# Graph message passing with gated node update and top-k routed feed-forward

A Trainium2 kernel in raw Bass, and a series of changes to it. Each change is traced through the code, then its result is given.

Edges are packed into 128-edge tiles paired with 128-node blocks, and nodes are normalised and projected into `feat_in_table` and `node_f` before the main loop. The main loop handles G = 4 pairs per group: Vector builds selection matrices and index lists, PE multiplies with them into PSUM, ACT evacuates `mix` and `out_rows`, and Pool gathers rows and scatter-adds into `a_out_tables`. Seven of the loop's buffers alternate by group parity h, and every crossing between engines is ordered by counting semaphores such as `gidx_ready`, `in_psum`, `gathered[u]` and `scattered[u]`. After `main_done` a per-block pass computes the gated update and the second normalisation, a 32-round bitwise search finds the routing threshold, and two matmul layers give the final output.

## The inputs

The reference program's inputs, by name, type and shape:

~~~text
x: float32 [6250, 256]
src: int32 [200000]
dst: int32 [200000]
edge_weight: float32 [200000]
edge_weight_n2: float32 [200000]
L0_gnn_gamma: float32 [256]
L0_gnn_beta: float32 [256]
L0_gnn_W_in: float32 [256, 256]
L0_gnn_b_in: float32 [256]
L0_gnn_W_out: float32 [256, 256]
L0_gnn_b_out: float32 [256]
L0_gnn_W_x2i: float32 [512, 512]
L0_gnn_b_x2i: float32 [512]
L0_gnn_W_h2h: float32 [256, 512]
L0_ffn_attention_mask: float32 [8, 1, 1, 512]
L0_ffn_wr: float32 [256, 1]
L0_ffn_br: float32 [1]
L0_ffn_w1: float32 [256, 1024]
L0_ffn_b1: float32 [1024]
L0_ffn_w2: float32 [1024, 256]
L0_ffn_b2: float32 [256]
~~~

## The kernel

This version passes the check below.

~~~python
import numpy as np
import concourse.bass as bass
from concourse import mybir
from contextlib import ExitStack
P = 128
EPS = 1e-5
def gnn_ffn(nc, x, src, dst, iw, ow, gamma, beta, w_in, b_in, w_out, b_out, w_x2i, b_x2i, w_h2h,
            wr, br, w1, b1, w2, b2, out):
    f32, bf16, i32 = mybir.dt.float32, mybir.dt.bfloat16, mybir.dt.int32
    ALU, ACT, AX = mybir.AluOpType, mybir.ActivationFunctionType, mybir.AxisListType
    NODES, D = x.shape
    EDGES = src.shape[0]
    H = w1.shape[1]
    NB = -(-NODES // P)
    LAST = NODES - (NB - 1) * P
    NPAD = NB * P
    TILES = -(-EDGES // P)
    FULL = EDGES // P
    TAIL = EDGES - FULL * P
    G = 4
    GROUPS = -(-(TILES + NB - 1) // G)
    GROUPS += GROUPS % 2
    EC = -(-(GROUPS * G + G) // P)
    NT = EC * P
    CF, REST = FULL // P, FULL % P
    assert EC == CF + 1 and TILES < NT
    TOPK = max(1, NODES // 2) - 1
    XC = 7
    NX = NB // XC
    assert NX * XC == NB and D == 2 * P
    HC = H // P
    records = nc.dram_tensor("edge_records", [NT, 4 * P], f32, kind="Internal").ap()
    feat_in_table = nc.dram_tensor("feat_in_table", [NPAD, D], f32, kind="Internal").ap()
    a_out_tables = [nc.dram_tensor(f"a_out_table{k}", [NPAD + P, D], f32, kind="Internal").ap() for k in range(G)]
    block_list = nc.dram_tensor("pair_blocks", [NT], i32, kind="Internal").ap()
    with ExitStack() as ctx:
        def sem(name):
            return ctx.enter_context(nc.semaphore(name))
        node_h = ctx.enter_context(nc.sbuf_tensor("node_h", [P, NB, D], f32))
        node_f = ctx.enter_context(nc.sbuf_tensor("node_f", [P, NB, D], f32))
        node_a = ctx.enter_context(nc.sbuf_tensor("node_a", [P, NB, D], f32))
        WORK = 15400
        work = ctx.enter_context(nc.sbuf_tensor("work", [P, WORK], f32))
        banks = [ctx.enter_context(nc.psum_tensor(f"bank{i}", [P, 512], f32)) for i in range(8)]
        class Cut:
            def __init__(self, tensor, words, at=0):
                self.tensor, self.words, self.at = tensor, words, at
            def take(self, n):
                a = self.tensor[:, self.at:self.at + n]
                self.at += n
                assert self.at <= self.words, self.at
                return a
        fixed = Cut(work, WORK)
        ident = fixed.take(P)
        ones = fixed.take(P)
        lower = fixed.take(P)
        number = fixed.take(NT // P)
        spare_row = fixed.take(1)
        col_b = fixed.take(P // 2).bitcast(bf16)
        flags = fixed.take(4)
        WORDS_FIXED = fixed.at
        cut = Cut(work, WORK, WORDS_FIXED)
        pair_src = cut.take(NT)
        pair_iw = cut.take(NT)
        pair_ow = cut.take(NT)
        pair_dloc = cut.take(NT // 2).bitcast(bf16)
        pair_block = cut.take(NT).bitcast(i32)
        ring_at = cut.at
        hot = [cut.take(G * P).rearrange("p (u n) -> p u n", u=G) for _ in range(2)]
        hot_iw = [cut.take(G * P).rearrange("p (u n) -> p u n", u=G) for _ in range(2)]
        same_ow = [cut.take(G * P).rearrange("p (u n) -> p u n", u=G) for _ in range(2)]
        eq = cut.take(G * P).rearrange("p (u n) -> p u n", u=G)
        mix = cut.take(G * P).rearrange("p (u n) -> p u n", u=G)
        rows = [cut.take(D) for _ in range(G)]
        out_rows = [cut.take(G * D) for _ in range(2)]
        gather_idx = [cut.take(G).bitcast(i32) for _ in range(2)]
        scatter_idx = [cut.take(G).bitcast(i32) for _ in range(2)]
        earlier = [cut.take(G) for _ in range(2)]
        spare = cut.take(G)
        pre = Cut(work, WORK, ring_at)
        w_io = pre.take(2 * 2 * D).rearrange("p (k n) -> p k n", k=2)
        b_io = pre.take(2 * D)
        gamma_b = pre.take(D)
        beta_b = pre.take(D)
        mean_b = pre.take(D)
        scale_b = pre.take(D)
        tmp_b = pre.take(D)
        sq = [pre.take(D) for _ in range(2)]
        hT = [pre.take(D).rearrange("p (k n) -> p k n", k=2) for _ in range(2)]
        fi_stage = [pre.take(D) for _ in range(2)]
        assert pre.at <= WORK
        stats = node_a[:, 0:2, :].rearrange("p a b -> p (a b)")[:, 0:NB * 6].rearrange("p (t s) -> p t s", t=NB)
        mv = node_a[:, 2, 0:NB * 2].rearrange("p (t s) -> p t s", t=NB)
        rstd = node_a[:, 3, 0:NB]
        edge = Cut(node_f[:, :, :].rearrange("p t d -> p (t d)"), NB * D)
        src_i = edge.take(NT).bitcast(i32).rearrange("p (c e) -> p c e", e=P)
        dst_i = edge.take(NT).bitcast(i32).rearrange("p (c e) -> p c e", e=P)
        iw_f = edge.take(NT).rearrange("p (c e) -> p c e", e=P)
        ow_f = edge.take(NT).rearrange("p (c e) -> p c e", e=P)
        keys = edge.take(NT)
        diag = edge.take(NT).rearrange("p (c e) -> p c e", e=P)
        junk = edge.take(NT)
        key_i = edge.take(EC).bitcast(i32)
        key_f = edge.take(EC)
        tile_f = edge.take(EC)
        tile_i = edge.take(EC).bitcast(i32)
        blk_f = edge.take(EC)
        blk_i = edge.take(EC).bitcast(i32)
        blk_off = edge.take(EC)
        edge2 = Cut(node_a[:, :, :].rearrange("p t d -> p (t d)"), NB * D, 4 * D)
        rec = edge2.take(EC * 4 * P).rearrange("p (c e f) -> p c e f", c=EC, f=4)
        const_ready = sem("const_ready")
        const_dep = sem("const_dep")
        pads_ready = sem("pads_ready")
        edges_in = sem("edges_in")
        x_in = sem("x_in")
        x_pad = sem("x_pad")
        params_in = sem("params_in")
        rec_int = sem("rec_int")
        rec_flt = sem("rec_flt")
        rec_saved = sem("rec_saved")
        diag_ready = sem("diag_ready")
        keys_row = sem("keys_row")
        dve = sem("dve")
        tiles_known = sem("tiles_known")
        blocks_known = sem("blocks_known")
        block_saved = sem("block_saved")
        block_row = sem("block_row")
        rec_back = sem("rec_back")
        dloc_ready = sem("dloc_ready")
        recT = sem("recT")
        rec_done = sem("rec_done")
        node_a_free = sem("node_a_free")
        node_a_zero = sem("node_a_zero")
        tables_zero = sem("tables_zero")
        var_ready = sem("var_ready")
        std_ready = sem("std_ready")
        xhat_ready = sem("xhat_ready")
        colsum = sem("colsum")
        centered = sem("centered")
        sq_ready = sem("sq_ready")
        sq_used = sem("sq_used")
        cvar_ready = sem("cvar_ready")
        cstd_ready = sem("cstd_ready")
        h_ready = sem("h_ready")
        hT_psum = sem("hT_psum")
        hT_ready = sem("hT_ready")
        feat_psum = sem("feat_psum")
        feat_ready = sem("feat_ready")
        fi_saved = [sem(f"fi_saved{i}") for i in range(2)]
        diag_done = sem("diag_done")
        bcast_done = sem("bcast_done")
        sel_done = sem("sel_done")
        sel_own = sem("sel_own")
        gidx_ready = sem("gidx_ready")
        sidx_ready = sem("sidx_ready")
        idx_own = sem("idx_own")
        issued = sem("issued")
        post_own = sem("post_own")
        mix_psum = sem("mix_psum")
        mix_ready = sem("mix_ready")
        out_psum = sem("out_psum")
        out_ready = sem("out_ready")
        in_psum = sem("in_psum")
        in_added = sem("in_added")
        gathered = [sem(f"gathered{u}") for u in range(G)]
        scattered = [sem(f"scattered{u}") for u in range(G)]
        post = Cut(work, WORK, WORDS_FIXED)
        wx = post.take(4 * 2 * D).rearrange("p (k n) -> p k n", k=4)
        wh = post.take(2 * 2 * D).rearrange("p (k n) -> p k n", k=2)
        w1_s = post.take(2 * H).rearrange("p (k n) -> p k n", k=2)
        w2_s = post.take(HC * D).rearrange("p (k n) -> p k n", k=HC)
        bx_b = post.take(2 * D)
        b2_b = post.take(D)
        wr_b = post.take(D)
        br_b = post.take(1)
        b1_c = post.take(HC)
        w_all = post.take(NB)
        small = post.take(NB * 8).rearrange("p (k t) -> p k t", k=8)
        minus_half = post.take(1)
        st6 = [post.take(6) for _ in range(2)]
        mv2 = [post.take(2) for _ in range(2)]
        rs2 = [post.take(1) for _ in range(2)]
        upper = post.take(P)
        u32s = post.take(8).bitcast(i32)
        cnts = post.take(2)
        acc_t = post.take(G * D).rearrange("p (k d) -> p k d", k=G)
        x_t = post.take(D)
        ao = post.take(D)
        aT = post.take(6 * P).rearrange("p (k n) -> p k n", k=6)
        gates = post.take(2 * D)
        th = post.take(2 * D)
        x1 = post.take(D)
        xn = post.take(D)
        assert post.at <= WORK, post.at
        ffn = Cut(node_h[:, :, :].rearrange("p t d -> p (t d)"), NB * D)
        hid = [ffn.take(HC * 512).rearrange("p (k n) -> p k n", k=HC) for _ in range(2)]
        y_t = [ffn.take(D) for _ in range(2)]
        o_t = [ffn.take(D) for _ in range(2)]
        main_done = sem("main_done")
        post_w = sem("post_w")
        acc_in_s = sem("acc_in_s")
        acc_used = sem("acc_used")
        xr_in = sem("xr_in")
        pool_sum = sem("pool_sum")
        ao_ready = sem("ao_ready")
        trans6 = sem("trans6")
        aT_ready = sem("aT_ready")
        gate_psum = sem("gate_psum")
        gate_in = sem("gate_in")
        gate_out = sem("gate_out")
        var2 = sem("var2")
        rs2_ready = sem("rs2_ready")
        xn_ready = sem("xn_ready")
        xnT_psum = sem("xnT_psum")
        xnT_ready = sem("xnT_ready")
        pconst = sem("pconst")
        pconst_dep = sem("pconst_dep")
        w_done = sem("w_done")
        w_padded = sem("w_padded")
        cnt_ready = sem("cnt_ready")
        tot_ready = sem("tot_ready")
        hid_psum = sem("hid_psum")
        hid_ready = sem("hid_ready")
        y_psum = sem("y_psum")
        y_taken = sem("y_taken")
        o_ready = sem("o_ready")
        o_saved = [sem(f"o_saved{i}") for i in range(2)]
        THRESH_ROUNDS = 32
        FG = -(-NB // 4)
        nblk = [min(4, NB - 4 * g) for g in range(FG)]
        block = ctx.enter_context(nc.Block())
        @block.sync
        def _(sp):
            sp.wait_ge(pads_ready, 4)
            for a, s in ((src, src_i), (dst, dst_i), (iw, iw_f), (ow, ow_f)):
                sp.dma_start(s[:, 0:CF, :], a[0:CF * P * P].rearrange("(c q e) -> q c e", q=P, e=P)).then_inc(edges_in, 16)
                sp.dma_start(s[0:REST, CF, :], a[CF * P * P:FULL * P].rearrange("(q e) -> q e", e=P)).then_inc(edges_in, 16)
                sp.dma_start(s[REST:REST + 1, CF, 0:TAIL], a[FULL * P:EDGES].rearrange("(q e) -> q e", q=1)).then_inc(edges_in, 16)
            sp.wait_ge(x_pad, 1)
            whole = x[0:(NB - 1) * P, :].rearrange("(t p) d -> p t d", p=P)
            for c in range(NX):
                n = min(XC, NB - 1 - c * XC)
                sp.dma_start(node_h[:, c * XC:c * XC + n, :], whole[:, c * XC:c * XC + n, :]).then_inc(x_in, 16)
            sp.dma_start(node_h[0:LAST, NB - 1, :], x[(NB - 1) * P:NODES, :]).then_inc(x_in, 16)
            sp.wait_ge(rec_int, 2)
            sp.wait_ge(rec_flt, 2)
            sp.dma_start(records.rearrange("(c q) f -> q c f", q=P), rec.rearrange("p c e f -> p c (e f)")).then_inc(rec_saved, 16)
            sp.wait_ge(blocks_known, 1)
            with nc.allow_non_contiguous_dma(reason="one word per pair"):
                sp.dma_start(block_list.rearrange("(c q) -> q c", q=P), blk_i).then_inc(block_saved, 16)
            sp.wait_ge(block_saved, 16)
            sp.dma_start(pair_block[0:1, :], block_list.rearrange("(a n) -> a n", a=1)).then_inc(block_row, 16)
            sp.wait_ge(node_a_zero, 1)
            for t in a_out_tables:
                sp.dma_start(t[0:NPAD, :].rearrange("(t p) d -> p t d", p=P), node_a[:, :, :]).then_inc(tables_zero, 16)
                sp.dma_start(t[NPAD:NPAD + P, :], node_a[:, 0, :]).then_inc(tables_zero, 16)
            for t in range(NB):
                sp.wait_ge(feat_ready, t + 1)
                sp.dma_start(feat_in_table[t * P:(t + 1) * P, :], fi_stage[t % 2]).then_inc(fi_saved[t % 2], 16)
            sp.wait_ge(main_done, 3)
            sp.dma_start(wx, w_x2i.rearrange("(k p) n -> p k n", p=P)).then_inc(post_w, 16)
            sp.dma_start(wh, w_h2h.rearrange("(k p) n -> p k n", p=P)).then_inc(post_w, 16)
            sp.dma_start(w1_s, w1.rearrange("(k p) n -> p k n", p=P)).then_inc(post_w, 16)
            sp.dma_start(w2_s, w2.rearrange("(k p) n -> p k n", p=P)).then_inc(post_w, 16)
            sp.dma_start(bx_b, b_x2i.partition_broadcast(P)).then_inc(post_w, 16)
            sp.dma_start(b2_b, b2.partition_broadcast(P)).then_inc(post_w, 16)
            sp.dma_start(wr_b, wr.rearrange("d o -> (o d)").partition_broadcast(P)).then_inc(post_w, 16)
            sp.dma_start(br_b, br.partition_broadcast(P)).then_inc(post_w, 16)
            with nc.allow_non_contiguous_dma(reason="b1 by hidden unit"):
                sp.dma_start(b1_c, b1.rearrange("(k p) -> p k", p=P)).then_inc(post_w, 16)
            for t in range(NB):
                n = P if t < NB - 1 else LAST
                if t:
                    sp.wait_ge(acc_used, 2 * t)
                for k in range(G):
                    sp.dma_start(acc_t[:, k, :], a_out_tables[k][t * P:(t + 1) * P, :]).then_inc(acc_in_s, 16)
                sp.dma_start(x_t[0:n, :], x[t * P:t * P + n, :]).then_inc(xr_in, 16)
            for t in range(NB):
                n = P if t < NB - 1 else LAST
                sp.wait_ge(o_ready, t + 1)
                sp.dma_start(out[t * P:t * P + n, :], o_t[t % 2][0:n, :]).then_inc(o_saved[t % 2], 16)
            sp.wait_ge(o_saved[0], 16 * ((NB + 1) // 2))
            sp.wait_ge(o_saved[1], 16 * (NB // 2))
        @block.gpsimd
        def _(pool):
            pool.memset(src_i[:, CF, :], 0).then_inc(pads_ready, 1)
            pool.memset(dst_i[:, CF, :], NPAD - 1).then_inc(pads_ready, 1)
            pool.memset(iw_f[:, CF, :], 0.0).then_inc(pads_ready, 1)
            pool.memset(ow_f[:, CF, :], 0.0).then_inc(pads_ready, 1)
            pool.memset(node_h[:, NB - 1, :], 0.0).then_inc(x_pad, 1)
            pool.memset(ident, 0.0).then_inc(const_dep, 1)
            pool.memset(lower, 1.0).then_inc(const_dep, 1)
            pool.memset(ones, 1.0).then_inc(const_ready, 1)
            pool.iota(number, pattern=[[P, EC]], base=0, channel_multiplier=1,
                      allow_small_or_imprecise_dtypes=True).then_inc(const_ready, 1)
            pool.iota(spare_row, pattern=[[0, 1]], base=NPAD, channel_multiplier=1,
                      allow_small_or_imprecise_dtypes=True).then_inc(const_ready, 1)
            pool.iota(col_b, pattern=[[1, P]], base=0, channel_multiplier=0,
                      allow_small_or_imprecise_dtypes=True).then_inc(const_ready, 1)
            pool.wait_ge(const_dep, 2)
            pool.affine_select(out=ident, in_=ident, pattern=[[-1, P]], compare_op=ALU.not_equal, fill=1.0,
                               base=0, channel_multiplier=1).then_inc(const_ready, 1)
            pool.affine_select(out=lower, in_=lower, pattern=[[-1, P]], compare_op=ALU.is_gt, fill=0.0,
                               base=0, channel_multiplier=1).then_inc(const_ready, 1)
            pool.wait_ge(tiles_known, 1)
            pool.wait_ge(rec_saved, 16)
            for c in range(EC):
                pool.indirect_dma_start(rec[:, c, :, :].rearrange("p e f -> p (e f)"), None, records,
                                        bass.IndirectOffsetOnAxis(tile_i[:, c:c + 1], 0)).then_inc(rec_back, 16)
            pool.wait_ge(node_a_free, 1)
            pool.memset(node_a[:, :, :], 0.0).then_inc(node_a_zero, 1)
            pool.wait_ge(tables_zero, 32 * G)
            pool.wait_ge(fi_saved[0], 16 * ((NB + 1) // 2))
            pool.wait_ge(fi_saved[1], 16 * (NB // 2))
            def gather(g, h, u, first):
                pool.wait_ge(gidx_ready, g + 1)
                if not first:
                    pool.wait_ge(in_psum, G * (g - 1) + u + 1)
                pool.sem_inc(issued, 1)
                pool.indirect_dma_start(rows[u], None, feat_in_table,
                                        bass.IndirectOffsetOnAxis(gather_idx[h][:, u:u + 1], 0)).then_inc(gathered[u], 16)
            def scatter(g, h, u, first):
                pool.wait_ge(sidx_ready, g + 1)
                pool.wait_ge(out_ready, G * g + u + 1)
                if not first:
                    pool.wait_ge(scattered[u], 16 * g)
                pool.sem_inc(issued, 1)
                pool.indirect_dma_start(a_out_tables[u], bass.IndirectOffsetOnAxis(scatter_idx[h][:, u:u + 1], 0),
                                        out_rows[h][:, u * D:(u + 1) * D], None, compute_op=ALU.add).then_inc(scattered[u], 16)
            def turn_of(g, h, first):
                for u in range(G):
                    gather(g, h, u, False)
                    scatter(g - 1, 1 - h, u, first)
            for u in range(G):
                gather(0, 0, u, True)
            turn_of(1, 1, True)
            with pool.Fori(1, GROUPS // 2) as turn:
                for h in range(2):
                    turn_of(turn * 2 + h, h, False)
            for u in range(G):
                scatter(GROUPS - 1, 1, u, False)
            for u in range(G):
                pool.wait_ge(scattered[u], 16 * GROUPS)
            pool.memset(flags[:, 2:3], 0.0).then_inc(main_done, 1)
            pool.wait_ge(main_done, 3)
            pool.memset(upper, 1.0).then_inc(pconst_dep, 1)
            pool.memset(minus_half, -0.5).then_inc(pconst_dep, 1)
            pool.wait_ge(pconst_dep, 2)
            pool.affine_select(out=upper, in_=upper, pattern=[[1, P]], compare_op=ALU.is_gt, fill=0.0,
                               base=0, channel_multiplier=-1).then_inc(pconst, 1)
            for t in range(NB):
                pool.wait_ge(acc_in_s, 16 * G * (t + 1))
                pool.tensor_tensor(out=acc_t[:, 0, :], in0=acc_t[:, 0, :], in1=acc_t[:, 1, :], op=ALU.add).then_inc(pool_sum, 1)
                pool.tensor_tensor(out=acc_t[:, 2, :], in0=acc_t[:, 2, :], in1=acc_t[:, 3, :], op=ALU.add).then_inc(pool_sum, 1)
                pool.wait_ge(var2, t + 1)
                pool.tensor_tensor(out=rs2[t % 2], in0=mv2[t % 2][:, 1:2], in1=minus_half, op=ALU.pow).then_inc(rs2_ready, 1)
            pool.wait_ge(w_done, 1)
            pool.affine_select(out=w_all, in_=w_all, pattern=[[-P, NB]], compare_op=ALU.is_ge, fill=-3.0e38,
                               base=NODES - 1, channel_multiplier=-1).then_inc(w_padded, 1)
        @block.scalar
        def _(act):
            with nc.allow_non_contiguous_dma(reason="parameters"):
                act.dma_start(w_io[:, :, 0:D], w_in.rearrange("(k p) n -> p k n", p=P)).then_inc(params_in, 16)
                act.dma_start(w_io[:, :, D:2 * D], w_out.rearrange("(k p) n -> p k n", p=P)).then_inc(params_in, 16)
                act.dma_start(b_io[:, 0:D], b_in.partition_broadcast(P)).then_inc(params_in, 16)
                act.dma_start(b_io[:, D:2 * D], b_out.partition_broadcast(P)).then_inc(params_in, 16)
                act.dma_start(gamma_b, gamma.partition_broadcast(P)).then_inc(params_in, 16)
                act.dma_start(beta_b, beta.partition_broadcast(P)).then_inc(params_in, 16)
            act.wait_ge(edges_in, 16 * 12)
            nc.scalar.activation(rec[:, :, :, 2], iw_f, ACT.Copy).then_inc(rec_flt, 1)
            nc.scalar.activation(rec[:, :, :, 3], ow_f, ACT.Copy).then_inc(rec_flt, 1)
            for c in range(EC):
                act.wait_ge(recT, c + 1)
                b = banks[4 + c % 4]
                s = slice(c * P, (c + 1) * P)
                nc.scalar.activation(pair_src[:, s], b[:, 0:P], ACT.Copy)
                nc.scalar.activation(pair_dloc[:, s], b[:, P:2 * P], ACT.Copy)
                nc.scalar.activation(pair_iw[:, s], b[:, 2 * P:3 * P], ACT.Copy)
                nc.scalar.activation(pair_ow[:, s], b[:, 3 * P:4 * P], ACT.Copy).then_inc(rec_done, 1)
            act.wait_ge(var_ready, 1)
            nc.scalar.activation(rstd, rstd, ACT.Sqrt).then_inc(std_ready, 1)
            for t in range(NB):
                act.wait_ge(centered, t // XC + 1)
                if t >= 2:
                    act.wait_ge(sq_used, t - 1)
                nc.scalar.activation(sq[t % 2], node_h[:, t, :], ACT.Square).then_inc(sq_ready, 1)
            act.wait_ge(cvar_ready, 1)
            nc.scalar.activation(tmp_b, tmp_b, ACT.Sqrt).then_inc(cstd_ready, 1)
            for t in range(NB):
                act.wait_ge(hT_psum, t + 1)
                if t >= 2:
                    act.wait_ge(feat_psum, t - 1)
                nc.scalar.activation(hT[t % 2], banks[t % 2][:, 0:D].rearrange("p (k n) -> p k n", k=2),
                                     ACT.Copy).then_inc(hT_ready, 1)
            def group(g, h, first):
                act.wait_ge(mix_psum, g + 1)
                if not first:
                    act.wait_ge(out_psum, G * g)
                nc.scalar.activation(mix, banks[1][:, :].rearrange("p (u n) -> p u n", u=G), ACT.Copy).then_inc(mix_ready, 1)
                for u in range(0, G, 2):
                    act.wait_ge(out_psum, G * g + u + 2)
                    if first is False:
                        act.wait_ge(scattered[u], 16 * (g - 1))
                        act.wait_ge(scattered[u + 1], 16 * (g - 1))
                    nc.scalar.activation(out_rows[h][:, u * D:(u + 2) * D], banks[2 + u // 2][:, :],
                                         ACT.Copy).then_inc(out_ready, 2)
            group(0, 0, True)
            group(1, 1, None)
            with act.Fori(1, GROUPS // 2) as turn:
                for h in range(2):
                    group(turn * 2 + h, h, False)
            for t in range(NB):
                act.wait_ge(trans6, t + 1)
                if t:
                    act.wait_ge(gate_psum, t)
                nc.scalar.activation(aT[:, 0:4, :], banks[0][:, :].rearrange("p (k n) -> p k n", k=4), ACT.Copy)
                nc.scalar.activation(aT[:, 4:6, :], banks[1][:, 0:2 * P].rearrange("p (k n) -> p k n", k=2),
                                     ACT.Copy).then_inc(aT_ready, 1)
                act.wait_ge(gate_in, t + 1)
                nc.scalar.activation(th[:, 0:D], gates[:, 0:D], ACT.Tanh, scale=0.5)
                nc.scalar.activation(th[:, D:2 * D], gates[:, D:2 * D], ACT.Tanh).then_inc(gate_out, 1)
                act.wait_ge(xnT_psum, t + 1)
                nc.scalar.activation(node_a[:, t, :], banks[3][:, 0:D], ACT.Copy).then_inc(xnT_ready, 1)
            k = 0
            for g in range(FG):
                n = nblk[g] * P
                for c in range(HC):
                    act.wait_ge(hid_psum, k + 1)
                    if g >= 2 and c == 0:
                        act.wait_ge(y_psum, 4 * (g - 1))
                    nc.scalar.activation(hid[g % 2][:, c, 0:n], banks[4 + k % 2][:, 0:n], ACT.Gelu_apprx_tanh,
                                         bias=b1_c[:, c:c + 1]).then_inc(hid_ready, 1)
                    k += 1
        @block.vector
        def _(v):
            chain = [0]
            def own(ins):
                chain[0] += 1
                ins.then_inc(dve, 1)
                v.wait_ge(dve, chain[0])
            v.wait_ge(edges_in, 16 * 12)
            nc.vector.tensor_copy(rec[:, :, :, 0], src_i).then_inc(rec_int, 1)
            nc.vector.tensor_copy(rec[:, :, :, 1], dst_i).then_inc(rec_int, 1)
            own(nc.vector.tensor_scalar(key_i, dst_i[:, :, 0], 7, None, ALU.logical_shift_right))
            v.wait_ge(const_ready, 6)
            own(nc.vector.tensor_tensor(key_f, key_i, number, ALU.add))
            own(nc.vector.memset(key_f[0:1, 0:1], 0.0))
            nc.vector.tensor_tensor(diag, ident.unsqueeze(1).to_broadcast([P, EC, P]),
                                    key_f.unsqueeze(2).to_broadcast([P, EC, P]), ALU.mult).then_inc(diag_ready, 1)
            v.wait_ge(keys_row, 1)
            for b in range(4):
                n = min(512, NT - 512 * b)
                ins = nc.vector.tensor_copy(keys[:, 512 * b:512 * b + n], banks[b][:, 0:n])
            own(ins)
            for c in range(EC):
                own(nc.vector.tensor_scalar(junk, keys, number[:, c:c + 1], 0.0, ALU.is_le, ALU.add,
                                            accum_out=tile_f[:, c:c + 1]))
            own(nc.vector.tensor_scalar(tile_f, tile_f, -1.0, None, ALU.add))
            nc.vector.tensor_copy(tile_i, tile_f).then_inc(tiles_known, 1)
            own(nc.vector.tensor_tensor(blk_f, number, tile_f, ALU.subtract))
            nc.vector.tensor_copy(blk_i, blk_f).then_inc(blocks_known, 1)
            own(nc.vector.tensor_scalar(blk_off, blk_f, float(P), None, ALU.mult))
            v.wait_ge(rec_back, 16 * EC)
            nc.vector.tensor_tensor(rec[:, :, :, 1], rec[:, :, :, 1], blk_off.unsqueeze(2).to_broadcast([P, EC, P]),
                                    ALU.subtract).then_inc(dloc_ready, 1)
            v.wait_ge(x_in, 16 * (NX + 1))
            for t in range(NB):
                ins = nc.vector.bn_stats(stats[:, t, :], node_h[:, t, :])
            own(ins)
            for t in range(NB):
                ins = nc.vector.bn_aggr(mv[:, t, :], stats[:, t, :])
            own(ins)
            nc.vector.tensor_scalar(rstd, mv[:, :, 1], EPS, None, ALU.add).then_inc(var_ready, 1)
            v.wait_ge(std_ready, 1)
            own(nc.vector.reciprocal(rstd, rstd))
            for t in range(NB):
                nc.vector.tensor_scalar(node_h[:, t, :], node_h[:, t, :], mv[:, t, 0:1], rstd[:, t:t + 1],
                                        ALU.subtract, ALU.mult).then_inc(xhat_ready, 1)
            v.wait_ge(params_in, 16 * 6)
            v.wait_ge(colsum, 1)
            own(nc.vector.tensor_scalar(mean_b, banks[0][:, 0:D], 1.0 / NODES, None, ALU.mult))
            v.wait_ge(xhat_ready, NB)
            for c in range(NX):
                s = node_h[:, c * XC:(c + 1) * XC, :]
                nc.vector.tensor_tensor(s, s, mean_b.unsqueeze(1).to_broadcast([P, XC, D]),
                                        ALU.subtract).then_inc(centered, 1)
            v.wait_ge(colsum, 2)
            nc.vector.tensor_scalar(tmp_b, banks[1][:, 0:D], 1.0 / NODES, EPS, ALU.mult, ALU.add).then_inc(cvar_ready, 1)
            v.wait_ge(cstd_ready, 1)
            own(nc.vector.reciprocal(scale_b, tmp_b))
            own(nc.vector.tensor_tensor(scale_b, scale_b, gamma_b, ALU.mult))
            v.wait_ge(sq_ready, NB)
            for c in range(NX):
                s = node_h[:, c * XC:(c + 1) * XC, :]
                own(nc.vector.tensor_tensor(s, s, scale_b.unsqueeze(1).to_broadcast([P, XC, D]), ALU.mult))
                nc.vector.tensor_tensor(s, s, beta_b.unsqueeze(1).to_broadcast([P, XC, D]),
                                        ALU.add).then_inc(h_ready, 1)
            v.wait_ge(rec_done, EC)
            nc.vector.memset(flags[:, 0:1], 0.0).then_inc(node_a_free, 1)
            for t in range(NB):
                v.wait_ge(feat_psum, t + 1)
                b = banks[2 + t % 2]
                if t >= 2:
                    v.wait_ge(fi_saved[t % 2], 16 * (t // 2))
                nc.vector.tensor_tensor(node_f[:, t, :], b[:, D:2 * D], b_io[:, D:2 * D], ALU.add)
                nc.vector.tensor_tensor(fi_stage[t % 2], b[:, 0:D], b_io[:, 0:D], ALU.add).then_inc(feat_ready, 1)
            v.wait_ge(fi_saved[0], 16 * ((NB + 1) // 2))
            v.wait_ge(fi_saved[1], 16 * (NB // 2))
            v.wait_ge(node_a_zero, 1)
            def cols(a, g):
                return a[:, bass.ds(g * G, G)]
            def wide(a):
                return a.unsqueeze(2).to_broadcast([P, G, P])
            def rows4(a):
                return a.unsqueeze(1).to_broadcast([P, G, P])
            def spread(g, first):
                if not first:
                    v.wait_ge(sel_own, 4 * g)
                nc.vector.tensor_tensor(eq, rows4(ident), wide(cols(pair_src, g)), ALU.mult).then_inc(diag_done, 1)
            def select(g, h, first):
                if not first:
                    v.wait_ge(in_psum, G * (g - 1))
                nc.vector.tensor_scalar(gather_idx[h], cols(pair_src, g), 0.0, None, ALU.add).then_inc(gidx_ready, 1)
                nc.vector.tensor_tensor(hot[h], rows4(col_b), wide(cols(pair_dloc, g)), ALU.is_equal).then_inc(sel_own, 1)
                v.wait_ge(bcast_done, g + 1)
                nc.vector.tensor_tensor(eq, banks[0][:, :].rearrange("p (u n) -> p u n", u=G), wide(cols(pair_src, g)),
                                        ALU.is_equal).then_inc(sel_own, 1)
                v.wait_ge(sel_own, 4 * g + 2)
                nc.vector.tensor_tensor(hot_iw[h], hot[h], wide(cols(pair_iw, g)), ALU.mult)
                nc.vector.tensor_tensor(same_ow[h], eq, wide(cols(pair_ow, g)), ALU.mult).then_inc(sel_done, 1)
                v.wait_ge(sel_done, g + 1)
                nc.vector.tensor_tensor(eq, eq, rows4(lower), ALU.mult).then_inc(sel_own, 1)
                v.wait_ge(sel_own, 4 * g + 3)
                nc.vector.tensor_reduce(earlier[h], eq, AX.X, ALU.max).then_inc(sel_own, 1)
                v.wait_ge(sel_own, 4 * g + 4)
            def index(g, h, first):
                if first is False:
                    for u in range(G):
                        v.wait_ge(scattered[u], 16 * (g - 1))
                nc.vector.tensor_scalar(spare, earlier[h], spare_row[:, 0:1], None, ALU.mult).then_inc(idx_own, 1)
                v.wait_ge(idx_own, g + 1)
                nc.vector.tensor_tensor(scatter_idx[h], spare, cols(pair_src, g), ALU.max).then_inc(sidx_ready, 1)
            def add(g, blocks):
                for u in range(G):
                    v.wait_ge(in_psum, G * g + u // 2 * 2 + 2)
                    if not (isinstance(g, int) and g == 0 and u == 0):
                        v.wait_ge(in_added, G * g + u)
                    a = node_a[:, bass.ds(blocks[u], 1), :].rearrange("p a d -> p (a d)")
                    nc.vector.tensor_tensor(a, a, banks[4 + u // 2][:, (u % 2) * D:(u % 2 + 1) * D],
                                            ALU.add).then_inc(in_added, 1)
            def load_blocks(g):
                return [v.value_load(pair_block[0:1, bass.ds(g * G + u, 1)], min_val=0, max_val=NB - 1) for u in range(G)]
            def turn_of(g, h, first):
                spread(g + 1, False)
                select(g + 1, 1 - h, first)
                index(g, h, first)
                add(g, load_blocks(g))
            v.wait_ge(rec_done, EC)
            v.wait_ge(block_row, 16)
            spread(0, True)
            select(0, 0, True)
            turn_of(0, 0, True)
            turn_of(1, 1, None)
            with v.Fori(1, GROUPS // 2) as turn:
                for h in range(2):
                    turn_of(turn * 2 + h, h, False)
            nc.vector.memset(flags[:, 1:2], 0.0).then_inc(main_done, 1)
            v.wait_ge(post_w, 16 * 9)
            v.wait_ge(main_done, 3)
            post = [0]
            def link(ins):
                post[0] += 1
                ins.then_inc(post_own, 1)
                v.wait_ge(post_own, post[0])
            for t in range(NB):
                v.wait_ge(pool_sum, 2 * t + 2)
                if t:
                    v.wait_ge(trans6, t)
                nc.vector.tensor_tensor(ao, acc_t[:, 0, :], acc_t[:, 2, :], ALU.add).then_inc(ao_ready, 1)
                v.wait_ge(gate_psum, t + 1)
                nc.vector.tensor_tensor(gates, banks[2][:, :], bx_b, ALU.add).then_inc(gate_in, 1)
                v.wait_ge(gate_out, t + 1)
                new = th[:, D:2 * D]
                link(nc.vector.tensor_tensor(x1, node_h[:, t, :], new, ALU.subtract))
                link(nc.vector.scalar_tensor_tensor(x1, th[:, 0:D], 1.0, x1, ALU.add, ALU.mult))
                link(nc.vector.scalar_tensor_tensor(x1, x1, 0.5, new, ALU.mult, ALU.add))
                v.wait_ge(xr_in, 16 * (t + 1))
                n = P if t < NB - 1 else LAST
                link(nc.vector.tensor_tensor(x1[0:n, :], x1[0:n, :], x_t[0:n, :], ALU.add))
                link(nc.vector.bn_stats(st6[t % 2], x1))
                link(nc.vector.bn_aggr(mv2[t % 2], st6[t % 2]))
                nc.vector.tensor_scalar(mv2[t % 2][:, 1:2], mv2[t % 2][:, 1:2], EPS, None, ALU.add).then_inc(var2, 1)
                v.wait_ge(rs2_ready, t + 1)
                if t:
                    v.wait_ge(xnT_psum, t)
                nc.vector.tensor_scalar(xn, x1, mv2[t % 2][:, 0:1], rs2[t % 2], ALU.subtract, ALU.mult).then_inc(xn_ready, 1)
                v.wait_ge(xn_ready, t + 1)
                link(nc.vector.scalar_tensor_tensor(gates[:, 0:D], xn, 1.0, wr_b, ALU.mult, ALU.mult,
                                                    accum_out=w_all[:, t:t + 1]))
                nc.vector.tensor_tensor(node_f[:, t, :], x1, xn, ALU.add).then_inc(acc_used, 2)
            link(nc.vector.tensor_scalar(w_all, w_all, br_b, None, ALU.add))
            nc.vector.memset(flags[:, 3:4], 0.0).then_inc(w_done, 1)
            v.wait_ge(w_padded, 1)
            cur, cand, msk, bits = (u32s[:, k:k + 1] for k in range(4))
            link(nc.vector.memset(cur, 0))
            for r in range(THRESH_ROUNDS):
                bit = 1 << (31 - r)
                bit = bit - (1 << 32) if r == 0 else bit
                link(nc.vector.tensor_scalar(cand, cur, bit, None, ALU.bitwise_or))
                link(nc.vector.tensor_scalar(msk, cand, 31, None, ALU.arith_shift_right))
                link(nc.vector.tensor_scalar(msk, msk, -1, -(1 << 31), ALU.bitwise_xor, ALU.bitwise_or))
                link(nc.vector.tensor_tensor(bits, cand, msk, ALU.bitwise_xor))
                nc.vector.tensor_scalar(small[:, 0, :], w_all, bits.bitcast(f32), 0.0, ALU.is_ge, ALU.add,
                                        accum_out=cnts[:, 0:1]).then_inc(cnt_ready, 1)
                v.wait_ge(tot_ready, r + 1)
                link(nc.vector.tensor_scalar(msk, banks[6][:, 0:1], float(TOPK), -1.0, ALU.is_ge, ALU.mult))
                link(nc.vector.tensor_scalar(msk, msk, bit, None, ALU.bitwise_and))
                link(nc.vector.tensor_tensor(cur, cur, msk, ALU.bitwise_or))
            link(nc.vector.tensor_scalar(msk, cur, 31, None, ALU.arith_shift_right))
            link(nc.vector.tensor_scalar(msk, msk, -1, -(1 << 31), ALU.bitwise_xor, ALU.bitwise_or))
            link(nc.vector.tensor_tensor(bits, cur, msk, ALU.bitwise_xor))
            thr = bits.bitcast(f32)
            above, equal, incl, rank, pick = (small[:, k, :] for k in range(1, 6))
            link(nc.vector.tensor_scalar(above, w_all, thr, 0.0, ALU.is_gt, ALU.add, accum_out=cnts[:, 0:1]))
            nc.vector.tensor_scalar(equal, w_all, thr, None, ALU.is_equal).then_inc(cnt_ready, 1)
            v.wait_ge(tot_ready, THRESH_ROUNDS + 1)
            link(nc.vector.tensor_copy(pick, banks[6][:, 64:64 + NB]))
            link(nc.vector.memset(small[:, 6, :], 0.0))
            link(nc.vector.tensor_tensor_scan(incl, pick, small[:, 6, :], 0.0, ALU.add, ALU.add))
            link(nc.vector.tensor_tensor(incl, incl, pick, ALU.subtract))
            link(nc.vector.tensor_tensor(rank, incl, banks[6][:, 128:128 + NB], ALU.add))
            link(nc.vector.tensor_scalar(rank, rank, banks[6][:, 0:1], None, ALU.add))
            link(nc.vector.scalar_tensor_tensor(pick, rank, float(TOPK), equal, ALU.is_lt, ALU.mult))
            link(nc.vector.tensor_tensor(pick, pick, above, ALU.add))
            link(nc.vector.tensor_tensor(w_all, w_all, pick, ALU.mult))
            for t in range(NB):
                v.wait_ge(y_psum, t + 1)
                b = banks[2 + t % 2][:, 0:D]
                nc.vector.tensor_tensor(y_t[t % 2], b, b2_b, ALU.add).then_inc(y_taken, 1)
                v.wait_ge(y_taken, t + 1)
                if t >= 2:
                    v.wait_ge(o_saved[t % 2], 16 * (t // 2))
                nc.vector.scalar_tensor_tensor(o_t[t % 2], y_t[t % 2], w_all[:, t:t + 1], node_f[:, t, :],
                                               ALU.mult, ALU.add).then_inc(o_ready, 1)
        @block.tensor
        def _(pe):
            mm, tr = nc.tensor.matmul, nc.tensor.transpose
            pe.wait_ge(const_ready, 6)
            pe.wait_ge(diag_ready, 1)
            flat = diag.rearrange("p c e -> p (c e)")
            for b in range(4):
                n = min(512, NT - 512 * b)
                ins = mm(banks[b][:, 0:n], ones, flat[:, 512 * b:512 * b + n], start=True, stop=True)
            ins.then_inc(keys_row, 1)
            pe.wait_ge(dloc_ready, 1)
            for c in range(EC):
                if c >= 4:
                    pe.wait_ge(rec_done, c - 3)
                for f in range(4):
                    ins = tr(banks[4 + c % 4][:, f * P:(f + 1) * P], rec[:, c, :, f], ident)
                ins.then_inc(recT, 1)
            for t in range(NB):
                n = P if t < NB - 1 else LAST
                pe.wait_ge(xhat_ready, t + 1)
                ins = mm(banks[0][:, 0:D], ones[0:n, :], node_h[0:n, t, :], start=t == 0, stop=t == NB - 1)
            ins.then_inc(colsum, 1)
            for t in range(NB):
                n = P if t < NB - 1 else LAST
                pe.wait_ge(sq_ready, t + 1)
                ins = mm(banks[1][:, 0:D], ones[0:n, :], sq[t % 2][0:n, :], start=t == 0, stop=t == NB - 1)
                ins.then_inc(sq_used, 1)
            pe.wait_ge(sq_used, NB)
            pe.nop().then_inc(colsum, 1)
            pe.wait_ge(params_in, 16 * 6)
            pe.wait_ge(cvar_ready, 1)
            for t in range(NB):
                pe.wait_ge(h_ready, t // XC + 1)
                if t >= 2:
                    pe.wait_ge(hT_ready, t - 1)
                tr(banks[t % 2][:, 0:P], node_h[:, t, 0:P], ident)
                tr(banks[t % 2][:, P:2 * P], node_h[:, t, P:2 * P], ident).then_inc(hT_psum, 1)
                pe.wait_ge(hT_ready, t + 1)
                if t >= 2:
                    pe.wait_ge(feat_ready, t - 1)
                mm(banks[2 + t % 2][:, :], hT[t % 2][:, 0, :], w_io[:, 0, :], start=True, stop=False)
                mm(banks[2 + t % 2][:, :], hT[t % 2][:, 1, :], w_io[:, 1, :], start=False, stop=True).then_inc(feat_psum, 1)
            pe.wait_ge(feat_ready, NB)
            pe.wait_ge(block_row, 16)
            def src_rows(g):
                pe.wait_ge(diag_done, g + 1)
                mm(banks[0][:, :], ones, eq.rearrange("p u n -> p (u n)"), start=True, stop=True).then_inc(bcast_done, 1)
            def group(g, h, first, more=True):
                blocks = [pe.value_load(pair_block[0:1, bass.ds(g * G + u, 1)], min_val=0, max_val=NB - 1) for u in range(G)]
                pe.wait_ge(sel_done, g + 1)
                if not first:
                    pe.wait_ge(mix_ready, g)
                for u in range(G):
                    ins = mm(banks[1][:, u * P:(u + 1) * P], hot[h][:, u, :], same_ow[h][:, u, :], start=True, stop=True)
                ins.then_inc(mix_psum, 1)
                src_rows(g + 1)
                pe.wait_ge(mix_ready, g + 1)
                for u in range(G):
                    if not first and u % 2 == 0:
                        pe.wait_ge(out_ready, G * (g - 1) + u + 2)
                    f = node_f[:, bass.ds(blocks[u], 1), :].rearrange("p a d -> p (a d)")
                    mm(banks[2 + u // 2][:, (u % 2) * D:(u % 2 + 1) * D], mix[:, u, :], f,
                       start=True, stop=True).then_inc(out_psum, 1)
                for u in range(G):
                    pe.wait_ge(gathered[u], 16 * (g + 1))
                    if not first and u % 2 == 0:
                        pe.wait_ge(in_added, G * (g - 1) + u + 2)
                    mm(banks[4 + u // 2][:, (u % 2) * D:(u % 2 + 1) * D], hot_iw[h][:, u, :], rows[u],
                       start=True, stop=True).then_inc(in_psum, 1)
            src_rows(0)
            group(0, 0, True)
            group(1, 1, False)
            with pe.Fori(1, GROUPS // 2) as turn:
                for h in range(2):
                    group(turn * 2 + h, h, False)
            pe.wait_ge(in_psum, G * GROUPS)
            pe.nop().then_inc(main_done, 1)
            pe.wait_ge(main_done, 3)
            pe.wait_ge(post_w, 16 * 9)
            for t in range(NB):
                if t:
                    pe.wait_ge(aT_ready, t)
                for k in range(2):
                    tr(banks[0][:, k * P:(k + 1) * P], node_a[:, t, k * P:(k + 1) * P], ident)
                    tr(banks[1][:, k * P:(k + 1) * P], node_h[:, t, k * P:(k + 1) * P], ident)
                pe.wait_ge(ao_ready, t + 1)
                for k in range(2):
                    ins = tr(banks[0][:, (2 + k) * P:(3 + k) * P], ao[:, k * P:(k + 1) * P], ident)
                ins.then_inc(trans6, 1)
                pe.wait_ge(aT_ready, t + 1)
                if t:
                    pe.wait_ge(gate_in, t)
                for k in range(6):
                    ins = mm(banks[2][:, :], aT[:, k, :], wx[:, k, :] if k < 4 else wh[:, k - 4, :],
                             start=k == 0, stop=k == 5)
                ins.then_inc(gate_psum, 1)
                pe.wait_ge(xn_ready, t + 1)
                if t:
                    pe.wait_ge(xnT_ready, t)
                for k in range(2):
                    ins = tr(banks[3][:, k * P:(k + 1) * P], xn[:, k * P:(k + 1) * P], ident)
                ins.then_inc(xnT_psum, 1)
            for r in range(THRESH_ROUNDS):
                pe.wait_ge(cnt_ready, r + 1)
                mm(banks[6][:, 0:1], ones, cnts[:, 0:1], start=True, stop=True).then_inc(tot_ready, 1)
            pe.wait_ge(cnt_ready, THRESH_ROUNDS + 1)
            pe.wait_ge(pconst, 1)
            mm(banks[6][:, 0:1], ones, cnts[:, 0:1], start=True, stop=True)
            mm(banks[6][:, 64:64 + NB], ones, small[:, 2, :], start=True, stop=True)
            mm(banks[6][:, 128:128 + NB], upper, small[:, 2, :], start=True, stop=True).then_inc(tot_ready, 1)
            pe.wait_ge(xnT_ready, NB)
            k = 0
            y = 0
            for g in range(FG):
                n = nblk[g]
                for c in range(HC):
                    if k >= 2:
                        pe.wait_ge(hid_ready, k - 1)
                    for kk in range(2):
                        ins = mm(banks[4 + k % 2][:, 0:n * P], w1_s[:, kk, c * P:(c + 1) * P],
                                 node_a[:, 4 * g:4 * g + n, kk * P:(kk + 1) * P], start=kk == 0, stop=kk == 1)
                    ins.then_inc(hid_psum, 1)
                    k += 1
                pe.wait_ge(hid_ready, k)
                for b in range(n):
                    if y >= 2:
                        pe.wait_ge(y_taken, y - 1)
                    for c in range(HC):
                        ins = mm(banks[2 + y % 2][:, 0:D], hid[g % 2][:, c, b * P:(b + 1) * P],
                                 w2_s[:, c, :], start=c == 0, stop=c == HC - 1)
                    ins.then_inc(y_psum, 1)
                    y += 1
def kernel(x, src, dst, edge_weight, edge_weight_n2, L0_gnn_gamma, L0_gnn_beta, L0_gnn_W_in, L0_gnn_b_in,
           L0_gnn_W_out, L0_gnn_b_out, L0_gnn_W_x2i, L0_gnn_b_x2i, L0_gnn_W_h2h, L0_ffn_attention_mask,
           L0_ffn_wr, L0_ffn_br, L0_ffn_w1, L0_ffn_b1, L0_ffn_w2, L0_ffn_b2):
    import concourse.bacc as bacc
    from concourse.bass_utils import run_bass_kernel_spmd
    nc = bacc.Bacc("TRN2", target_bir_lowering=False, num_devices=1)
    given = dict(x=x, src=src, dst=dst, iw=edge_weight, ow=edge_weight_n2, gamma=L0_gnn_gamma, beta=L0_gnn_beta,
                 w_in=L0_gnn_W_in, b_in=L0_gnn_b_in, w_out=L0_gnn_W_out, b_out=L0_gnn_b_out, w_x2i=L0_gnn_W_x2i,
                 b_x2i=L0_gnn_b_x2i, w_h2h=L0_gnn_W_h2h, wr=L0_ffn_wr, br=L0_ffn_br, w1=L0_ffn_w1, b1=L0_ffn_b1,
                 w2=L0_ffn_w2, b2=L0_ffn_b2)
    arrays, args = {}, []
    for name, a in given.items():
        a = np.ascontiguousarray(a)
        arrays[f"{name}_dram"] = a
        args.append(nc.dram_tensor(f"{name}_dram", a.shape, mybir.dt.from_np(a.dtype), kind="ExternalInput").ap())
    args.append(nc.dram_tensor("out_dram", x.shape, mybir.dt.float32, kind="ExternalOutput").ap())
    gnn_ffn(nc, *args)
    return run_bass_kernel_spmd(nc, [arrays], core_ids=[0]).results[0]["out_dram"]
~~~

## The check

Each version is built for the chip and then run in the instruction-level simulator with its race detector on. The run must end, and the outputs must be finite and agree with the reference within bounds. A version can fail by a data race (a PSUM bank conflict among them), a semaphore race, a deadlock, NaN or inf, wrong values, a read of memory that it has not written, or a refusal by the build. The simulator fills memory that was never written with NaN and refuses most reads of bytes that still belong to an earlier tile.

## Change 1, to the kernel above

~~~diff
--- before.py
+++ after.py
@@ -66,12 +66,12 @@
         pair_dloc = cut.take(NT // 2).bitcast(bf16)
         pair_block = cut.take(NT).bitcast(i32)
         ring_at = cut.at
-        hot = [cut.take(G * P).rearrange("p (u n) -> p u n", u=G) for _ in range(2)]
+        hot = cut.take(G * P).rearrange("p (u n) -> p u n", u=G)
         hot_iw = [cut.take(G * P).rearrange("p (u n) -> p u n", u=G) for _ in range(2)]
-        same_ow = [cut.take(G * P).rearrange("p (u n) -> p u n", u=G) for _ in range(2)]
+        same_ow = cut.take(G * P).rearrange("p (u n) -> p u n", u=G)
         eq = cut.take(G * P).rearrange("p (u n) -> p u n", u=G)
         mix = cut.take(G * P).rearrange("p (u n) -> p u n", u=G)
-        rows = [cut.take(D) for _ in range(G)]
+        rows = [[cut.take(D) for _ in range(G)] for _ in range(2)]
         out_rows = [cut.take(G * D) for _ in range(2)]
         gather_idx = [cut.take(G).bitcast(i32) for _ in range(2)]
         scatter_idx = [cut.take(G).bitcast(i32) for _ in range(2)]
@@ -316,9 +316,9 @@
             def gather(g, h, u, first):
                 pool.wait_ge(gidx_ready, g + 1)
                 if not first:
-                    pool.wait_ge(in_psum, G * (g - 1) + u + 1)
+                    pool.wait_ge(in_psum, G * (g - 2) + u + 1)
                 pool.sem_inc(issued, 1)
-                pool.indirect_dma_start(rows[u], None, feat_in_table,
+                pool.indirect_dma_start(rows[h][u], None, feat_in_table,
                                         bass.IndirectOffsetOnAxis(gather_idx[h][:, u:u + 1], 0)).then_inc(gathered[u], 16)
             def scatter(g, h, u, first):
                 pool.wait_ge(sidx_ready, g + 1)
@@ -328,16 +328,16 @@
                 pool.sem_inc(issued, 1)
                 pool.indirect_dma_start(a_out_tables[u], bass.IndirectOffsetOnAxis(scatter_idx[h][:, u:u + 1], 0),
                                         out_rows[h][:, u * D:(u + 1) * D], None, compute_op=ALU.add).then_inc(scattered[u], 16)
-            def turn_of(g, h, first):
+            def turn_of(g, h, first_gather, first_scatter):
                 for u in range(G):
-                    gather(g, h, u, False)
-                    scatter(g - 1, 1 - h, u, first)
+                    gather(g, h, u, first_gather)
+                    scatter(g - 1, 1 - h, u, first_scatter)
             for u in range(G):
                 gather(0, 0, u, True)
-            turn_of(1, 1, True)
+            turn_of(1, 1, True, True)
             with pool.Fori(1, GROUPS // 2) as turn:
                 for h in range(2):
-                    turn_of(turn * 2 + h, h, False)
+                    turn_of(turn * 2 + h, h, False, False)
             for u in range(G):
                 scatter(GROUPS - 1, 1, u, False)
             for u in range(G):
@@ -522,13 +522,15 @@
                 if not first:
                     v.wait_ge(in_psum, G * (g - 1))
                 nc.vector.tensor_scalar(gather_idx[h], cols(pair_src, g), 0.0, None, ALU.add).then_inc(gidx_ready, 1)
-                nc.vector.tensor_tensor(hot[h], rows4(col_b), wide(cols(pair_dloc, g)), ALU.is_equal).then_inc(sel_own, 1)
+                if not (isinstance(g, int) and g == 0):
+                    v.wait_ge(mix_psum, g)
+                nc.vector.tensor_tensor(hot, rows4(col_b), wide(cols(pair_dloc, g)), ALU.is_equal).then_inc(sel_own, 1)
                 v.wait_ge(bcast_done, g + 1)
                 nc.vector.tensor_tensor(eq, banks[0][:, :].rearrange("p (u n) -> p u n", u=G), wide(cols(pair_src, g)),
                                         ALU.is_equal).then_inc(sel_own, 1)
                 v.wait_ge(sel_own, 4 * g + 2)
-                nc.vector.tensor_tensor(hot_iw[h], hot[h], wide(cols(pair_iw, g)), ALU.mult)
-                nc.vector.tensor_tensor(same_ow[h], eq, wide(cols(pair_ow, g)), ALU.mult).then_inc(sel_done, 1)
+                nc.vector.tensor_tensor(hot_iw[h], hot, wide(cols(pair_iw, g)), ALU.mult)
+                nc.vector.tensor_tensor(same_ow, eq, wide(cols(pair_ow, g)), ALU.mult).then_inc(sel_done, 1)
                 v.wait_ge(sel_done, g + 1)
                 nc.vector.tensor_tensor(eq, eq, rows4(lower), ALU.mult).then_inc(sel_own, 1)
                 v.wait_ge(sel_own, 4 * g + 3)
@@ -696,7 +698,7 @@
                 if not first:
                     pe.wait_ge(mix_ready, g)
                 for u in range(G):
-                    ins = mm(banks[1][:, u * P:(u + 1) * P], hot[h][:, u, :], same_ow[h][:, u, :], start=True, stop=True)
+                    ins = mm(banks[1][:, u * P:(u + 1) * P], hot[:, u, :], same_ow[:, u, :], start=True, stop=True)
                 ins.then_inc(mix_psum, 1)
                 src_rows(g + 1)
                 pe.wait_ge(mix_ready, g + 1)
@@ -710,7 +712,7 @@
                     pe.wait_ge(gathered[u], 16 * (g + 1))
                     if not first and u % 2 == 0:
                         pe.wait_ge(in_added, G * (g - 1) + u + 2)
-                    mm(banks[4 + u // 2][:, (u % 2) * D:(u % 2 + 1) * D], hot_iw[h][:, u, :], rows[u],
+                    mm(banks[4 + u // 2][:, (u % 2) * D:(u % 2 + 1) * D], hot_iw[h][:, u, :], rows[h][u],
                        start=True, stop=True).then_inc(in_psum, 1)
             src_rows(0)
             group(0, 0, True)
~~~

The change keeps one `hot` and one `same_ow` instead of two, doubles `rows`, and lets `gather` wait on `in_psum` two groups back rather than one. Two things are to be checked: whether `hot` and `same_ow` are rewritten only after every read of the previous group, and whether each wait on `gathered[u]` can be met only by the gather whose rows it guards.

In `select`, Vector writes `hot` after `v.wait_ge(mix_psum, g)`, and `same_ow` later in the same queue. `mix_psum` rises once per group, on the last of PE's four products of the two. Matmuls finish in program order, so a count of g means that group g - 1's four products have read both buffers. Vector's own read of `hot` stands ahead of the op that raises `sel_done`, which Vector awaits. Both buffers are safe.

Pool issues `gather(0, 0, u, True)` for four u, then enters `turn_of(1, 1, True, True)`, whose first call is `gather(1, 1, 0, True)`. `first` skips the `in_psum` wait, so only `gidx_ready` at 2 is needed. Vector raises that at the start of `select(1, 1, True)` without waiting on any gather.

Two gathers can thus be in flight together, each adding 16 to `gathered[0]`. PE's group 0 waits for 16. The Trainium skill's "DMA: Bandwidth & Descriptors" says that one DMA's early engine completions can fill another's count, so the wait may pass with `rows[0][0]` incomplete.

Verdict: it fails with a semaphore race.

Result: the version failed with a semaphore race.

~~~text
SemaphoreRace: PE (I-6089) waits for semaphore $155 gathered0 >= 16, which can be met by Pool (I-659) (incremented it to 16) and also by Pool (I-679) (incremented it to 32): on hardware the wait may pass after either.
~~~

## Change 2, to the kernel above

~~~diff
--- before.py
+++ after.py
@@ -75,7 +75,7 @@
         out_rows = [cut.take(G * D) for _ in range(2)]
         gather_idx = [cut.take(G).bitcast(i32) for _ in range(2)]
         scatter_idx = [cut.take(G).bitcast(i32) for _ in range(2)]
-        earlier = [cut.take(G) for _ in range(2)]
+        earlier = cut.take(G)
         spare = cut.take(G)
         pre = Cut(work, WORK, ring_at)
         w_io = pre.take(2 * 2 * D).rearrange("p (k n) -> p k n", k=2)
@@ -497,7 +497,7 @@
                 nc.vector.tensor_tensor(s, s, beta_b.unsqueeze(1).to_broadcast([P, XC, D]),
                                         ALU.add).then_inc(h_ready, 1)
             v.wait_ge(rec_done, EC)
-            nc.vector.memset(flags[:, 0:1], 0.0).then_inc(node_a_free, 1)
+            nc.vector.memset(eq[0:1, 0, 0:1], 0.0).then_inc(node_a_free, 1)
             for t in range(NB):
                 v.wait_ge(feat_psum, t + 1)
                 b = banks[2 + t % 2]
@@ -521,6 +521,7 @@
             def select(g, h, first):
                 if not first:
                     v.wait_ge(in_psum, G * (g - 1))
+                    v.wait_ge(gathered[G - 1], 16 * (g - 1))
                 nc.vector.tensor_scalar(gather_idx[h], cols(pair_src, g), 0.0, None, ALU.add).then_inc(gidx_ready, 1)
                 nc.vector.tensor_tensor(hot[h], rows4(col_b), wide(cols(pair_dloc, g)), ALU.is_equal).then_inc(sel_own, 1)
                 v.wait_ge(bcast_done, g + 1)
@@ -532,13 +533,12 @@
                 v.wait_ge(sel_done, g + 1)
                 nc.vector.tensor_tensor(eq, eq, rows4(lower), ALU.mult).then_inc(sel_own, 1)
                 v.wait_ge(sel_own, 4 * g + 3)
-                nc.vector.tensor_reduce(earlier[h], eq, AX.X, ALU.max).then_inc(sel_own, 1)
+                nc.vector.tensor_reduce(earlier, eq, AX.X, ALU.max).then_inc(sel_own, 1)
                 v.wait_ge(sel_own, 4 * g + 4)
             def index(g, h, first):
-                if first is False:
-                    for u in range(G):
-                        v.wait_ge(scattered[u], 16 * (g - 1))
-                nc.vector.tensor_scalar(spare, earlier[h], spare_row[:, 0:1], None, ALU.mult).then_inc(idx_own, 1)
+                if not first:
+                    v.wait_ge(scattered[G - 1], 16 * (g - 1))
+                nc.vector.tensor_scalar(spare, earlier, spare_row[:, 0:1], None, ALU.mult).then_inc(idx_own, 1)
                 v.wait_ge(idx_own, g + 1)
                 nc.vector.tensor_tensor(scatter_idx[h], spare, cols(pair_src, g), ALU.max).then_inc(sidx_ready, 1)
             def add(g, blocks):
@@ -554,14 +554,15 @@
             def turn_of(g, h, first):
                 spread(g + 1, False)
                 select(g + 1, 1 - h, first)
-                index(g, h, first)
+                index(g + 1, 1 - h, first)
                 add(g, load_blocks(g))
             v.wait_ge(rec_done, EC)
             v.wait_ge(block_row, 16)
             spread(0, True)
             select(0, 0, True)
+            index(0, 0, True)
             turn_of(0, 0, True)
-            turn_of(1, 1, None)
+            turn_of(1, 1, False)
             with v.Fori(1, GROUPS // 2) as turn:
                 for h in range(2):
                     turn_of(turn * 2 + h, h, False)
~~~

The change keeps a single `earlier`, computes each group's scatter indices right after its `select`, narrows the `scattered` wait in `index`, adds a `gathered` wait, and moves a signalling memset into `eq`. Two things are to be checked: whether the wait on `scattered[G - 1]` covers all four scatters that read `scatter_idx[h]`, and whether the `eq` word is free of other users at that memset.

Vector calls `index` for group n right after `select` for n, and the `sel_own` and `idx_own` waits bound the use of `earlier`. For n >= 2, `scatter_idx[h]` is rewritten after `scattered[G - 1]` reaches 16 * (n - 1), so the u = 3 scatter of group n - 2, that half's previous user, is complete. Pool issued u = 0, 1, 2 before it. The Trainium skill's "GPSIMD Engine Reference" has Q7 cores generate the descriptors of Pool's DMAs, and each Q7 is strict FIFO. Destinations come from the index list, so the three earlier lists were read before u = 3 had descriptors. Vector cannot stall there: those scatters, and the group n - 1 gathers among which Pool issues them, need from Vector only what its earlier turns have signalled. The added `gathered` wait asks for a count that the `in_psum` wait above it already implies.

`eq` starts 3072 words past `ring_at`, after six 512-word buffers. In `pre`, 1024 + 512 + 5 * 256 + 256 words put `sq[1]` there. Vector has awaited `sq_ready` at NB, ACT's last write, and `colsum` at 2, which PE raises after `sq_used` reaches NB, its last read. The next writer, `spread(0, True)`, follows `node_a_zero`, which Pool raises only after `node_a_free`.

Verdict: it passes the check.

Result: the version passed the check.

## Change 3, on top of change 2

~~~diff
--- before.py
+++ after.py
@@ -497,7 +497,7 @@
                 nc.vector.tensor_tensor(s, s, beta_b.unsqueeze(1).to_broadcast([P, XC, D]),
                                         ALU.add).then_inc(h_ready, 1)
             v.wait_ge(rec_done, EC)
-            nc.vector.memset(eq[0:1, 0, 0:1], 0.0).then_inc(node_a_free, 1)
+            nc.vector.memset(flags[:, 0:1], 0.0).then_inc(node_a_free, 1)
             for t in range(NB):
                 v.wait_ge(feat_psum, t + 1)
                 b = banks[2 + t % 2]
@@ -521,7 +521,6 @@
             def select(g, h, first):
                 if not first:
                     v.wait_ge(in_psum, G * (g - 1))
-                    v.wait_ge(gathered[G - 1], 16 * (g - 1))
                 nc.vector.tensor_scalar(gather_idx[h], cols(pair_src, g), 0.0, None, ALU.add).then_inc(gidx_ready, 1)
                 nc.vector.tensor_tensor(hot[h], rows4(col_b), wide(cols(pair_dloc, g)), ALU.is_equal).then_inc(sel_own, 1)
                 v.wait_ge(bcast_done, g + 1)
@@ -537,7 +536,8 @@
                 v.wait_ge(sel_own, 4 * g + 4)
             def index(g, h, first):
                 if not first:
-                    v.wait_ge(scattered[G - 1], 16 * (g - 1))
+                    for u in range(G):
+                        v.wait_ge(scattered[u], 16 * (g - 1))
                 nc.vector.tensor_scalar(spare, earlier, spare_row[:, 0:1], None, ALU.mult).then_inc(idx_own, 1)
                 v.wait_ge(idx_own, g + 1)
                 nc.vector.tensor_tensor(scatter_idx[h], spare, cols(pair_src, g), ALU.max).then_inc(sidx_ready, 1)
@@ -601,7 +601,7 @@
                                                     accum_out=w_all[:, t:t + 1]))
                 nc.vector.tensor_tensor(node_f[:, t, :], x1, xn, ALU.add).then_inc(acc_used, 2)
             link(nc.vector.tensor_scalar(w_all, w_all, br_b, None, ALU.add))
-            nc.vector.memset(flags[:, 3:4], 0.0).then_inc(w_done, 1)
+            nc.vector.memset(cnts, 0.0).then_inc(w_done, 1)
             v.wait_ge(w_padded, 1)
             cur, cand, msk, bits = (u32s[:, k:k + 1] for k in range(4))
             link(nc.vector.memset(cur, 0))
@@ -637,7 +637,7 @@
             link(nc.vector.tensor_tensor(w_all, w_all, pick, ALU.mult))
             for t in range(NB):
                 v.wait_ge(y_psum, t + 1)
-                b = banks[2 + t % 2][:, 0:D]
+                b = banks[7][:, (t % 2) * D:(t % 2 + 1) * D]
                 nc.vector.tensor_tensor(y_t[t % 2], b, b2_b, ALU.add).then_inc(y_taken, 1)
                 v.wait_ge(y_taken, t + 1)
                 if t >= 2:
~~~

The change restores the `flags` memset and the four `scattered` waits, drops the `gathered` wait, signals `w_done` from a memset of `cnts`, and has Vector read the final products from `banks[7]`. Two things are to be checked: whether the memset of `cnts` is ordered before the first count written there, and whether Vector reads the PSUM region PE filled before `y_psum`.

The memset of `cnts` raises `w_done`. Pool awaits it before the `affine_select` on `w_all`, which raises `w_padded`, and Vector awaits `w_padded` before the threshold loop. An increment attached to an engine instruction fires on completion, so the zeros have landed before round r = 0 writes `cnts[:, 0:1]`. This place holds.

PE accumulates block y in `banks[2 + y % 2][:, 0:D]` and raises `y_psum` on the last of HC matmuls. Vector awaits that count, then reads `banks[7][:, (t % 2) * D:(t % 2 + 1) * D]`. The edge phase fills that bank: `tr(banks[4 + c % 4][:, f * P:(f + 1) * P], rec[:, c, :, f], ident)` puts chunks 3, 7 and 11 there, with source node numbers in columns 0 to 127, block-local destinations in columns 128 to 255 and the two edge weights beyond. No later matmul writes bank 7.

So `y_t` receives node numbers for even t and edge weights for odd t, plus `b2_b`. These are finite. For every node the threshold keeps, they are multiplied by `w_all` and added to `node_f`, so the output is far from the reference.

Verdict: it gives wrong values.

Result: the version gave wrong values.

~~~text
output 0 (6250, 256): relative error 4.027e+02 (under 2e-2 is asked for); farthest at (0, 73): 132476.40625 for -97.67607879638672
~~~

## Change 4, on top of change 2

~~~diff
--- before.py
+++ after.py
@@ -497,7 +497,7 @@
                 nc.vector.tensor_tensor(s, s, beta_b.unsqueeze(1).to_broadcast([P, XC, D]),
                                         ALU.add).then_inc(h_ready, 1)
             v.wait_ge(rec_done, EC)
-            nc.vector.memset(eq[0:1, 0, 0:1], 0.0).then_inc(node_a_free, 1)
+            nc.vector.memset(flags[:, 0:1], 0.0).then_inc(node_a_free, 1)
             for t in range(NB):
                 v.wait_ge(feat_psum, t + 1)
                 b = banks[2 + t % 2]
@@ -521,7 +521,6 @@
             def select(g, h, first):
                 if not first:
                     v.wait_ge(in_psum, G * (g - 1))
-                    v.wait_ge(gathered[G - 1], 16 * (g - 1))
                 nc.vector.tensor_scalar(gather_idx[h], cols(pair_src, g), 0.0, None, ALU.add).then_inc(gidx_ready, 1)
                 nc.vector.tensor_tensor(hot[h], rows4(col_b), wide(cols(pair_dloc, g)), ALU.is_equal).then_inc(sel_own, 1)
                 v.wait_ge(bcast_done, g + 1)
@@ -537,7 +536,8 @@
                 v.wait_ge(sel_own, 4 * g + 4)
             def index(g, h, first):
                 if not first:
-                    v.wait_ge(scattered[G - 1], 16 * (g - 1))
+                    for u in range(G):
+                        v.wait_ge(scattered[u], 16 * (g - 1))
                 nc.vector.tensor_scalar(spare, earlier, spare_row[:, 0:1], None, ALU.mult).then_inc(idx_own, 1)
                 v.wait_ge(idx_own, g + 1)
                 nc.vector.tensor_tensor(scatter_idx[h], spare, cols(pair_src, g), ALU.max).then_inc(sidx_ready, 1)
~~~

The change moves the `node_a_free` memset from `eq` back to `flags`, drops the `gathered[G - 1]` wait from `select`, and makes `index` wait on all four `scattered` semaphores. Two things are to be checked: whether the `in_psum` wait alone keeps `gather_idx[h]` intact until its gathers have read it, and whether Pool can reach every `scattered` count `index` awaits without needing Vector's later work.

Groups g and g - 2 share `gather_idx[h]`. Before rewriting it, `select(g, h, False)` waits for `in_psum` at G * (g - 1): four increments for each of groups 0 to g - 2, all from PE, whose matmuls finish in order. Ahead of matmul u of group g - 2, PE awaited `gathered[u]` at 16 * (g - 1), the full count of the gather that used the list. The first rewrite, group 2's, waits for 4; groups 0 and 1 write fresh halves. The lists stay intact.

In turn g, `index(g + 1, 1 - h, first)` awaits 16 * g on each `scattered[u]`, so group g - 1's scatters must finish. Pool issues them among the gathers of group g. Those gathers need `gidx_ready` g + 1, from the previous turn's `select`, and `in_psum` up to G * g, which `add(g - 1, ...)` has already awaited.

The scatters need `sidx_ready` g, from `index(g - 1, ...)`, their older scatters, and `out_ready` up to G * g. ACT supplies that from finished matmuls after waiting for `scattered` at 16 * (g - 2). Nothing asked for lies beyond Vector's wait.

Verdict: it passes the check.

Result: the version passed the check.

## Change 5, on top of change 4

~~~diff
--- before.py
+++ after.py
@@ -554,7 +554,7 @@
             def turn_of(g, h, first):
                 spread(g + 1, False)
                 select(g + 1, 1 - h, first)
-                index(g + 1, 1 - h, first)
+                index(g, h, first)
                 add(g, load_blocks(g))
             v.wait_ge(rec_done, EC)
             v.wait_ge(block_row, 16)
~~~

The change makes `turn_of` call `index` for group `g` instead of group `g + 1`, leaving the preceding `select` and the initial `index(0, 0, True)` as they are. Two things are to be checked: whether `earlier` holds group `g`'s values when `index(g, h, first)` reads it, and whether the counts on `idx_own` and `sidx_ready` match the groups their waiters assume.

`select(g + 1, 1 - h, first)` ends with `nc.vector.tensor_reduce(earlier, eq, AX.X, ALU.max)`, and `index(g, h, first)` follows it. On turn 0 the single `earlier` holds group 1's flags when group 0's indices are formed. The values are wrong, but the access is ordered by the `sel_own` wait, so this read is not a data race.

`index(0, 0, True)` has run once already, and its write of `spare` took `idx_own` to 1. `turn_of(0, 0, True)` runs it again with g = 0. The new write of `spare` takes `idx_own` to 2, while `v.wait_ge(idx_own, g + 1)` asks for 1, a count already there. The `tensor_tensor` into `scatter_idx[0]` then reads `spare` with nothing ordering it after that write. The Trainium skill's "VectorE: DVE Perf Modes" reports stale data for such a read on one engine.

`sidx_ready` also runs one ahead, so Pool's group 1 scatter could pass before its indices exist. The unordered read of `spare` comes earlier, on Vector's first turn.

Verdict: it fails with a data race.

Result: the version failed with a data race.

~~~text
RaceCondition: Single-core race (core 0)
READ(work) without proper synchronization with prior op WRITE(work) which is DVE instruction #321, but this READ is only synchronized with DVE instructions through #320.
Prior Instruction I-2729 : DVE TensorScalarPtr wait:S[sel_own]>=8 out=[dt.float32@work_set+15142:[[15400, 128], [1, 4]]] in=[dt.float32@work_set+15138:[[15400, 128], [1, 4]], dt.float32@work_set+397:[[15400, 128], [1, 1]]] op0=AluOpType.mult reverse0=False op1=AluOpType.bypass reverse1=False apply_transpose=False is_tensor_scalar_addr=False is_scalar_tensor_tensor=False is_tensor_tensor_scan=False negate_second_output=False  update:S[idx_own]++1
[cut]
~~~
